# A change to a kernel

A Trainium2 kernel in raw Bass. Each change is traced through the code before it is run; then its result is given, and at the end why.

## The inputs

From the reference program:

~~~python
kernel_name = 'mk_prb_d1_jaxref_r8_b42707'
_drawn_inputs = setup_inputs
def setup_inputs(seed: int=0):
    np.random.seed(seed)
    _w = jnp.asarray
    def _L0_attn_setup():
        import jax, jax.numpy as jnp
        import numpy as np
        B, T, D, R = (4, 256, 128, 32)
        key = jax.random.key(seed)
        kx, ku = jax.random.split(key)
        x = jax.random.normal(kx, (B, T, D), dtype=jnp.float32)
        U = jax.random.normal(ku, (D, R), dtype=jnp.float32) * 0.05
        return {'x': x, 'U': U}
    _L0_attn_in = _L0_attn_setup()
    def _L0_ffn_setup():
        import jax, jax.numpy as jnp
        import numpy as np
        B, S, H = (4, 256, 128)
        E, K = (8, 2)
        I_R, I_S = (4 * H, 8 * H)
        CAP_FACTOR = 1.25
        SCALE = 1.0
        key = jax.random.key(seed)
        ks = jax.random.split(key, 9)
        std = 0.02
        return {'x': jax.random.normal(ks[0], (B, S, H), jnp.float32), 'router_w': std * jax.random.normal(ks[1], (E, H), jnp.float32), 'rg': std * jax.random.normal(ks[2], (E, H, I_R), jnp.float32), 'ru': std * jax.random.normal(ks[3], (E, H, I_R), jnp.float32), 'rd': std * jax.random.normal(ks[4], (E, I_R, H), jnp.float32), 'sg': std * jax.random.normal(ks[5], (H, I_S), jnp.float32), 'su': std * jax.random.normal(ks[6], (H, I_S), jnp.float32), 'sd': std * jax.random.normal(ks[7], (I_S, H), jnp.float32)}
    _L0_ffn_in = _L0_ffn_setup()
    _d = {'L0_attn_x': _L0_attn_in['x'], 'L0_attn_U': _L0_attn_in['U'], 'L0_ffn_router_w': _L0_ffn_in['router_w'], 'L0_ffn_rg': _L0_ffn_in['rg'], 'L0_ffn_ru': _L0_ffn_in['ru'], 'L0_ffn_rd': _L0_ffn_in['rd'], 'L0_ffn_sg': _L0_ffn_in['sg'], 'L0_ffn_su': _L0_ffn_in['su'], 'L0_ffn_sd': _L0_ffn_in['sd']}
    _x0 = _d['L0_attn_x']
    _d['L0_attn_x'] = jax.random.normal(jax.random.fold_in(jax.random.key(seed), 1), (4, 512, 128), dtype=_x0.dtype)
    del _x0
    return _d
def setup_inputs(seed=0):
    import zlib
    import numpy as np
    out = dict(_drawn_inputs(seed))
    spreads = {}
    factors = {'L0_attn_U': 8.0,
     'L0_ffn_router_w': 8.0,
     'L0_ffn_rg': 8.0,
     'L0_ffn_ru': 8.0,
     'L0_ffn_rd': 8.0,
     'L0_ffn_sg': 6.802,
     'L0_ffn_su': 6.762,
     'L0_ffn_sd': 6.765}
    for name, (base, spread) in spreads.items():
        noise = np.random.default_rng([zlib.crc32(name.encode()), seed]).standard_normal(out[name].shape)
        drawn = base * np.exp(spread * noise) if base else spread * noise
        out[name] = jnp.asarray(drawn.astype(out[name].dtype))
    for name, factor in factors.items():
        out[name] = (out[name] * factor).astype(out[name].dtype)
    return out
~~~

## The kernel

This version passes the check below. Parts that the changes do not touch are left out, as marked.

~~~python
from contextlib import ExitStack
import concourse.bass as bass
from concourse import mybir
ALU = mybir.AluOpType
ACT = mybir.ActivationFunctionType
AX_X = mybir.AxisListType.X
F32 = mybir.dt.float32
F32R = mybir.dt.float32r
BF16 = mybir.dt.bfloat16
I32 = mybir.dt.int32
P = 128
LN_EPS = 1e-5
# ... lines 13 to 15 left out
def moe_attention_kernel(nc, x_in, U_in, rw_in, rg_in, ru_in, rd_in, sg_in, su_in, sd_in, out):
    B, S, D = x_in.shape
    R = U_in.shape[1]
    E, _, IR = rg_in.shape
    IS = sg_in.shape[1]
    assert D == P and S == 512 and R == 32 and TOP_K == 2
    T = B * S
    NT = T // P
    TG = S // P
# ... lines 25 to 37 left out
    ON_DVE = [TG // 2] + [TG - 1] * (B - 1)
    WIDE = range(1, EARLY)
    NR = slice(3 * R, 3 * R + 4)
# ... lines 41 to 47 left out
    at = {chunk: q for q, chunk in enumerate(ORDER)}
# ... lines 49 to 68 left out
    def width(q):
        return S if ORDER[q][0] == "block" else CAP
# ... lines 71 to 79 left out
    with ExitStack() as ctx:
        def sb(name, shape, dt=F32):
            return ctx.enter_context(nc.sbuf_tensor(name, shape, dt))
        def sem(name):
            return ctx.enter_context(nc.semaphore(name))
# ... lines 85 to 92 left out
        fill = sb("fill", [P, RW])
        minus_ones = sb("minus_ones", [P, P])
        tri = sb("tri", [P, P], BF16)
        ones_bf = sb("ones_bf", [P, P], BF16)
        ones_f = sb("ones_f", [P, P])
        e_ids = sb("e_ids", [P, E])
        e_ids_i = sb("e_ids_i", [P, E], I32)
        from_lo = sb("from_lo", [P, 1])
        minus_lo = sb("minus_lo", [P, 1])
        first_two = sb("first_two", [P, 1])
        last_two = sb("last_two", [P, 1])
        seg = sb("seg", [P, E * NT])
        place_i = sb("place_i", [P, NT], I32)
        place = sb("place", [P, 2, NT])
        later = sb("later", [P, NT])
# ... lines 108 to 114 stand in the diff
        U_raw = sb("U_raw", [P, R])
        U_hi = sb("U_hi", [P, 3, R], F32R)
        U_lo = sb("U_lo", [P, 3, R], F32R)
        yL = sb("yL", [P, T], F32R)
        yR = sb("yR", [P, T], F32R)
        rden = sb("rden", [P, NT])
        stats = sb("stats", [P, NT, 6])
        mv = sb("mv", [P, NT, 2])
        ve = sb("ve", [P, 2, NT])
        root = sb("root", [P, 2, NT])
        nw_a = sb("nw_a", [P, 2, NT])
        nw_b = sb("nw_b", [P, 2, NT])
        nw_c = sb("nw_c", [P, 2, NT])
        rstd = sb("rstd", [P, 2, NT])
        nmr = sb("nmr", [P, NT])
# ... lines 130 to 163 left out
        def down_weights_of(e):
            s = e % RD
            if s < 2:
                return rd_hi[:, s, :, :], rd_lo[:, s, :, :]
            return rd_more[:, s - 2, 0, :, :], rd_more[:, s - 2, 1, :, :]
        xg = sb("xg", [P, XB, 3, RW])
        xgT_hi = sb("xgT_hi", [P, 2, CAP], F32R)
        xgT_lo = sb("xgT_lo", [P, 2, CAP], F32R)
        silu = sb("silu", [P, 2, S])
        hid_s = sb("hid_s", [P, CS, S])
        hid_hi = sb("hid_hi", [P, PARTS, S], F32R)
        hid_lo = sb("hid_lo", [P, PARTS, S], F32R)
        assert CS == 2 * TG and B % 2 == 0
        assert CS * D + 2 * CR * D <= T
        sd_hi, sd_lo = [t[:, 0:CS * D].rearrange("p (c d) -> p c d", c=CS) for t in (yL, yR)]
# ... lines 179 to 190 stand in the diff
        with ExitStack() as room:
            routed = room.enter_context(nc.sbuf_tensor("routed", [P, 2, NT, D], F32))
        bank = [ctx.enter_context(nc.psum_tensor(f"bank{i}", [P, 512], F32)) for i in range(8)]
        gate_b = [bank[0], bank[2], bank[4]]
        up_b = [bank[1], bank[3], bank[5]]
        up_ring = [bank[1], bank[3], bank[4]]
# ... lines 197 to 202 stand in the diff
            return gate_b[bank_set(q)]
        def up_bank(q):
            return up_b[bank_set(q)] if q < FIRST else up_ring[(q - FIRST) % 3]
        rw_ps = turn_b[1][:, 2 * P:2 * P + E]
        assert 4 * E == P // B
        lg_ps = bank[5][:, 0:NT * E]
        rank_cols = slice(NT * 2 * E, NT * 3 * E)
        rank_ps = bank[5][:, rank_cols].rearrange("p (e t) -> p e t", e=E)
        tot_ps = bank[5][:, NT * 3 * E:NT * 4 * E]
        x_in_s = [sem(f"x_loaded{g}") for g in range(B)]
        rw_loaded, U_loaded = sem("rw_loaded"), sem("U_loaded")
        sw_loaded = [sem(f"sw_loaded{h}") for h in range(3)]
        sd_loaded = sem("sd_loaded")
        ew_loaded = [sem(f"ew_loaded{i}") for i in range(2)]
        rd_loaded = [sem(f"rd_loaded{i}") for i in range(2)]
# ... lines 218 to 220 left out
        scattered = sem("scattered")
# ... lines 222 to 228 left out
        fill_set, fill_zeroed = sem("fill_set"), sem("fill_zeroed")
        ones_set = sem("ones_set")
        wgt_ready = sem("wgt_ready")
        dve_const = sem("dve_const")
        dve_step = sem("dve_step")
        ve_ready = sem("ve_ready")
        root_ready = sem("root_ready")
        rstd_ready, nmr_ready = sem("rstd_ready"), sem("nmr_ready")
        xn_ready = sem("xn_ready")
        xn_ready_act = sem("xn_ready_act")
        rwT_zeroed = sem("rwT_zeroed")
        rwT_turned, rwT_hi_s, rwT_ready = sem("rwT_turned"), sem("rwT_hi_s"), sem("rwT_ready")
        U_hi_s, U_ready = sem("U_hi_s"), sem("U_ready")
        xnT_turned, xnT_hi_s, xnT_ready = sem("xnT_turned"), sem("xnT_hi_s"), sem("xnT_ready")
# ... lines 243 to 248 stand in the diff
        pos_ready = sem("pos_ready")
        slots_ready = sem("slots_ready")
        places_ready = sem("places_ready")
        score_done, prob_ready = sem("score_done"), sem("prob_ready")
        att_done, att_added = sem("att_done"), sem("att_added")
        sw_hi_s, sw_ready, sw_ready_dve = sem("sw_hi_s"), sem("sw_ready"), sem("sw_ready_dve")
        ew_hi_s, ew_split_dve, ew_split_pool = sem("ew_hi_s"), sem("ew_split_dve"), sem("ew_split_pool")
        rd_hi_s, rd_split_dve, rd_split_pool = sem("rd_hi_s"), sem("rd_split_dve"), sem("rd_split_pool")
        xg_turned, xg_hi_s, xg_ready = sem("xg_turned"), sem("xg_hi_s"), sem("xg_ready")
        gate_done, chunk_done = sem("gate_done"), sem("chunk_done")
        silu_ready, hid_ready = sem("silu_ready"), sem("hid_ready")
        first_down, end_down, turned = sem("first_down"), sem("end_down"), sem("turned")
        sd_hi_s, sd_split = sem("sd_hi_s"), sem("sd_split")
        hid_hi_s, hid_split, parts_used = sem("hid_hi_s"), sem("hid_split"), sem("parts_used")
# ... lines 263 to 275 left out
        block = ctx.enter_context(nc.Block())
        @block.sync
        def _(sp):
# ... lines 279 to 290 left out
            def load_x(g):
                sp.dma_start(acc[:, TG * g:TG * g + TG, :], x_v[g]).then_inc(x_in_s[g], 16)
            def load_shared(h, first, last):
                cols = slice(2 * P * first, 2 * P * last)
                sp.dma_start(sw_raw[:, 0, cols], sg_in[:, cols]).then_inc(sw_loaded[h], 16)
                sp.dma_start(sw_raw[:, 1, cols], su_in[:, cols]).then_inc(sw_loaded[h], 16)
# ... lines 297 to 332 left out
            def load_routed(k):
                for g in range(B):
                    sp.dma_start(routed[:, k, TG * g:TG * g + TG, :].rearrange("p t d -> p (t d)"), routed_v[k, g]
# ... lines 336 to 359 left out
            for g in range(B - 1):
                sp.wait_ge(summed, B + g + 1)
                sp.dma_start(out_v[g], acc[:, TG * g:TG * g + TG, :]).then_inc(out_written, 16)
            for h in range(2):
                sp.wait_ge(block_added, B + h)
                sp.dma_start(out_v[B - 1][:, 2 * h:2 * h + 2, :],
                             acc[:, TG * (B - 1) + 2 * h:TG * (B - 1) + 2 * h + 2, :]).then_inc(out_written, 16)
            sp.wait_ge(out_written, 16 * (B + 1))
        @block.gpsimd
        def _(pool):
# ... lines 370 to 374 left out
            G = nc.gpsimd
            G.iota(fill[:, 1:2].bitcast(I32), pattern=[[0, 1]], base=2 * T, channel_multiplier=0
                   ).then_inc(fill_set, 1)
            G.memset(minus_ones[:, :], -1.0)
            after(G.memset(ones_f[:, :], 1.0))
            G.affine_select(out=ident[:, :], in_=ones_f[:, :], compare_op=ALU.is_equal,
                            fill=0.0, base=0, pattern=[[-1, P]], channel_multiplier=1)
            G.affine_select(out=tri[:, :], in_=minus_ones[:, :], compare_op=ALU.is_ge,
                            fill=0.0, base=0, pattern=[[-1, P]], channel_multiplier=1)
            G.iota(place_i[:, :], pattern=[[1, NT]], base=0, channel_multiplier=NT)
            G.iota(slot0_i[:, :, :], pattern=[[CAP, E], [0, NT]], base=0, channel_multiplier=0)
            G.iota(e_ids_i[:, :], pattern=[[1, E]], base=0, channel_multiplier=0).then_inc(ids_set, 1)
            K0 = 3 * R
            G.affine_select(out=first_two[:, :], in_=ones_f[:, 0:1], compare_op=ALU.is_ge,
                            fill=0.0, base=K0 + 1, pattern=[[0, 1]], channel_multiplier=-1)
            G.affine_select(out=last_two[:, :], in_=ones_f[:, 0:1], compare_op=ALU.is_ge,
                            fill=0.0, base=-(K0 + 2), pattern=[[0, 1]], channel_multiplier=1)
            after(G.affine_select(out=from_lo[:, :], in_=minus_ones[:, 0:1], compare_op=ALU.is_ge,
                                  fill=0.0, base=-(K0 + 1), pattern=[[0, 1]], channel_multiplier=1))
            G.affine_select(out=minus_lo[:, :], in_=from_lo[:, :], compare_op=ALU.is_ge,
                            fill=0.0, base=K0 + 2, pattern=[[0, 1]], channel_multiplier=-1)
            G.affine_select(out=seg[:, :].rearrange("p (e t) -> p e t", e=E),
# ... lines 397 to 399 left out
            pool.wait_ge(consts, 1)
            G.memset(xg[TAIL:P, :, 2, :], 0.0).then_inc(xg_padded, 1)
            pool.wait_ge(xg_padded, 1)
            def split_shared(i):
                cols = slice(2 * P * i, 2 * P * (i + 1))
                pool.wait_ge(sw_hi_s, i + 1)
                G.tensor_tensor(sw_lo[:, :, cols], sw_raw[:, :, cols], sw_hi[:, :, cols].bitcast(F32),
                                ALU.subtract).then_inc(sw_ready, 1)
            split_shared(0)
            split_shared(1)
            pool.wait_ge(xnT_turned, 2)
            pool.wait_ge(U_hi_s, 1)
            for j in range(3):
                last = G.tensor_tensor(U_lo[:, j, :], U_raw[:, :], U_hi[:, j, :].bitcast(F32), ALU.subtract)
# ... lines 414 to 419 stand in the diff
            pool.wait_ge(row2_copied, 16)
            pool.wait_ge(wgt_ready, 1)
            pool.wait_ge(places_ready, 1)
            pool.wait_ge(slots_ready, 1)
            for t in range(NT):
                for k, row in enumerate((row1, row2)):
                    G.indirect_dma_start(
                        slots_dram, bass.IndirectOffsetOnAxis(slot_i[:, k, t:t + 1], 0), row[:, t, 0:RW], None,
                        bounds_check=E * CAP - 1, oob_is_err=False).then_inc(scattered, 16)
            def split_weights(e):
                pool.wait_ge(ew_hi_s, 2 * (e + 1))
                hi, lo = weights_of(e)
                G.tensor_tensor(lo, ew_raw[:, e % 2, :, :], hi.bitcast(F32), ALU.subtract).then_inc(ew_split_pool, 1)
            def split_down_weights(e):
                pool.wait_ge(rd_hi_s, e + 1)
                hi, lo = down_weights_of(e)
                G.tensor_tensor(lo, rd_raw[:, e % 2, :, :], hi.bitcast(F32), ALU.subtract).then_inc(rd_split_pool, 1)
            def write_routed(e):
                pool.wait_ge(eo_ready, e + 1)
                for r in range(3):
                    n = P if r < 2 else TAIL
                    G.indirect_dma_start(
# ... lines 442 to 452 left out
        def _(act):
            C = nc.scalar
            def root_of(gs):
                ts = slice(TG * gs[0], TG * (gs[-1] + 1))
                act.wait_ge(ve_ready, pass_of[gs[0]] + 1)
                C.activation(root[:, :, ts], ve[:, :, ts], ACT.Sqrt, scale=0.25).then_inc(root_ready, 1)
            def normalize(g):
                act.wait_ge(nmr_ready, pass_of[g] + 1)
                for t in range(TG * g + ON_DVE[g], TG * g + TG):
                    last = C.activation(xn[:, t, :], acc[:, t, :], ACT.Identity, bias=nmr[:, t:t + 1],
                                        scale=rstd[:, 0, t:t + 1])
                last.then_inc(xn_ready_act, 1)
            def turned_hi(g):
                act.wait_ge(xnT_turned, g + 1)
                C.copy(xnT_hi[:, S * g:S * g + S], turn_b[g % 2][:, :]).then_inc(xnT_hi_s, 1)
            def y_hi(g):
                cols = slice(S * g, S * g + S)
# ... lines 470 to 484 stand in the diff
                             bias=first_two[NR, 0:1], scale=last_two[NR, 0:1]).then_inc(yL_ready, 1)
            def exps(b):
                for j in range(TG):
                    t = TG * b + j
                    act.wait_ge(score_done, t + 1)
                    if j == 0 and b >= 2:
                        act.wait_ge(att_done, 2 * (b - 1))
                    C.activation(probs[:, b % 2, j, :], bank[j][:, :], ACT.Exp, scale=2.0
                                 ).then_inc(prob_ready, 1)
            def silu_chunk(q):
                act.wait_ge(gate_done, q + 1)
                if q >= 2:
                    act.wait_ge(hid_ready, q - 1)
                n = width(q)
                C.activation(silu[:, q % 2, 0:n], gate_bank(q)[:, 0:n], ACT.Silu).then_inc(silu_ready, 1)
            def split_hi(q):
# ... lines 501 to 504 left out
                C.copy(hid_hi[:, w % PARTS, 0:n], up_bank(q)[:, 0:n]).then_inc(hid_hi_s, 1)
            def copy_out(job):
# ... lines 507 to 509 left out
                C.copy(turned_out[:, 0:width(q)], sums_b[:, 0:width(q)]).then_inc(out_copied, 1)
            def round_weights(e, w):
                if w == 0:
# ... lines 513 to 515 left out
                    elif e >= 3:
                        act.wait_ge(att_done, 2 * B)
                C.copy(weights_of(e)[0][:, w, :], ew_raw[:, e % 2, w, :]).then_inc(ew_hi_s, 1)
            def round_down_weights(e):
# ... lines 520 to 522 left out
                elif e >= 2:
                    act.wait_ge(y_ready, B)
                    act.wait_ge(lg_done, 1)
                C.copy(down_weights_of(e)[0], rd_raw[:, e % 2, :, :]).then_inc(rd_hi_s, 1)
            def slots_hi(e):
# ... lines 528 to 530 left out
                C.copy(xgT_hi[:, e % 2, :], turn_b[0][:, 0:CAP]).then_inc(xg_hi_s, 1)
            def round_shared(i):
                cols = slice(2 * P * i, 2 * P * (i + 1))
                act.wait_ge(sw_loaded[min(i, 2)], 32)
                C.copy(sw_hi[:, :, cols], sw_raw[:, :, cols]).then_inc(sw_hi_s, 1)
# ... lines 536 to 541 left out
            C.copy(rwT[:, B - 1, 0:E], rw_ps).then_inc(rwT_hi_s, 1)
            round_shared(1)
            act.wait_ge(U_loaded, 16)
            for j in range(3):
                last = C.copy(U_hi[:, j, :], U_raw[:, :])
            last.then_inc(U_hi_s, 1)
            root_of(PASSES[1])
            silu_chunk(0)
            round_shared(2)
            normalize(1)
            silu_chunk(1)
            normalize(2)
            turned_hi(1)
            normalize(3)
            turned_hi(2)
            silu_chunk(2)
            turned_hi(3)
            round_shared(3)
            silu_chunk(3)
            silu_chunk(4)
            act.wait_ge(lgT_done, B)
            C.copy(lgT[:, :], bank[4][:, :]).then_inc(lgT_copied, 1)
# ... lines 564 to 590 stand in the diff
                if job_after(q) is not None:
                    copy_out(job_after(q))
                silu_chunk(q)
                if q == CLOSE:
                    copy_out(len(JOBS) - 1)
                if q - 1 in nth_split:
                    split_hi(q - 1)
                if kind == "block" and i == WIDE[0]:
                    if c == 0:
                        round_down_weights(0)
                    elif c in (1, 2):
                        round_weights(1, c - 1)
                    elif c == 3:
                        round_down_weights(1)
                    elif c in (4, 5):
                        round_weights(2, c - 4)
                    elif c == 6:
                        round_down_weights(2)
                elif kind == "block" and i == EARLY - 1:
                    if c < 2:
                        round_weights(3, c)
                    elif c == 2:
                        round_down_weights(3)
                    elif c in (3, 4):
                        round_weights(4, c - 3)
                    elif c == 6:
                        slots_hi(0)
                elif kind == "expert":
                    if c == 1 and i + 1 < E:
                        slots_hi(i + 1)
                    if c in (0, 1) and i >= 1 and i + EW - 1 < E:
                        round_weights(i + EW - 1, c)
                    if c == 3 and i >= 1 and i + RD - 1 < E:
                        round_down_weights(i + RD - 1)
        @block.vector
        def _(dve):
            steps = [0]
            V = nc.vector
            def mark(ins):
                steps[0] += 1
                ins.then_inc(dve_step, 1)
            def settle():
                dve.wait_ge(dve_step, steps[0])
            def then(ins):
                mark(ins)
# ... lines 636 to 642 stand in the diff
            dve.wait_ge(ids_set, 1)
            V.tensor_copy(e_ids[:, :], e_ids_i[:, :])
            V.tensor_copy(place[:, 0, :], place_i[:, :])
            then(V.tensor_copy(slot0[:, :, :], slot0_i[:, :, :]))
            V.tensor_scalar(place[:, 1, :], place[:, 0, :], float(T), None, ALU.add)
            V.tensor_scalar(slot_end[:, :, :], slot0[:, :, :], float(CAP), None, ALU.add)
            by_row = ident[:, :].rearrange("p (g i e) -> p g i e", g=B, e=E)
            V.tensor_tensor(fold[:, :, :], by_row[:, :, 0, :], by_row[:, :, 1, :], ALU.add
                            ).then_inc(dve_const, 1)
            def stats_of(g):
                dve.wait_ge(x_in_s[g], 16)
                for t in range(TG * g, TG * g + TG):
                    last = V.bn_stats(stats[:, t, :], acc[:, t, :])
                mark(last)
            def variances_of(gs):
                settle()
                ts = slice(TG * gs[0], TG * (gs[-1] + 1))
# ... lines 660 to 665 left out
            def rstd_of(gs):
                ts = slice(TG * gs[0], TG * (gs[-1] + 1))
# ... lines 668 to 677 left out
            def normalize(g):
                for t in range(TG * g, TG * g + ON_DVE[g]):
                    last = V.tensor_scalar(xn[:, t, :], acc[:, t, :], mv[:, t, 0:1], rstd[:, 0, t:t + 1],
                                           ALU.subtract, ALU.mult)
                last.then_inc(xn_ready, 1)
            def turned_lo(g):
                cols = slice(S * g, S * g + S)
                dve.wait_ge(xnT_hi_s, g + 1)
                V.tensor_tensor(xnT_lo[:, cols], turn_b[g % 2][:, :], xnT_hi[:, cols].bitcast(F32),
                                ALU.subtract).then_inc(xnT_ready, 1)
# ... lines 688 to 690 left out
            def route_logits():
                dve.wait_ge(lg_done, 1)
                then(V.tensor_tensor(z[:, :, :].rearrange("p (g j) e -> p j g e", g=B),
                                     lg_ps.rearrange("p (j g e) -> p j g e", j=TG, g=B),
                                     rms[:, :].rearrange("p (g j o) -> p j g o", g=B, o=1
                                                         ).to_broadcast([P, TG, B, E]), ALU.mult))
                mark(V.tensor_reduce(m1[:, :], z[:, :, :], AX_X, ALU.max))
            def route_best():
                settle()
                then(V.tensor_tensor(z2[:, :, :], z[:, :, :], per_token(m1[:, :]), ALU.subtract))
# ... lines 701 to 730 left out
            def route_slots():
# ... lines 732 to 734 left out
                V.tensor_tensor(pos[:, :, :], incl[:, :, :], rank_ps, ALU.add).then_inc(pos_ready, 1)
                dve.wait_ge(pos_ready, 1)
                then(V.tensor_tensor(over[:, :, :], pos[:, :, :], slot_end[:, :, :], ALU.is_ge))
                then(V.scalar_tensor_tensor(out=flat(slot[:, :, :]), in0=flat(over[:, :, :]),
                                            scalar=float(2 * NO_SLOT), in1=flat(pos[:, :, :]),
                                            op0=ALU.mult, op1=ALU.add))
                for k in range(2):
                    last = V.tensor_tensor(pick[:, k, :, :], chosen[:, k, :, :],
                                           slot[:, :, :].rearrange("p e t -> p t e"), ALU.mult)
                then(last)
                then(V.tensor_reduce(slot_f[:, :, :], pick[:, :, :, :], AX_X, ALU.add))
                V.tensor_scalar(slot_i[:, :, :], slot_f[:, :, :], float(NO_SLOT), None, ALU.min
                                ).then_inc(slots_ready, 1)
            def route_weights():
                dve.wait_ge(e2_ready, 1)
                then(V.tensor_scalar(e2p[:, :], e2[:, :], 1.0, None, ALU.add))
                then(V.reciprocal(row1[:, :, 0], e2p[:, :]))
# ... lines 752 to 767 stand in the diff
                                first_two[NR, 0:1], last_two[NR, 0:1], ALU.mult, ALU.add).then_inc(y_ready, 1)
            def add_attention(b, h):
                dve.wait_ge(att_done, 2 * b + h + 1)
                o = down_b[h][:, 0:2 * (D + 1)].rearrange("p (r c) -> p r c", r=2)
                t = TG * b + 2 * h
                then(V.reciprocal(rden[:, t:t + 2], o[:, :, D]))
                for r in range(2):
                    last = V.scalar_tensor_tensor(out=acc[:, t + r, :], in0=o[:, r, 0:D],
                                                  scalar=rden[:, t + r:t + r + 1], in1=acc[:, t + r, :],
                                                  op0=ALU.mult, op1=ALU.add)
                last.then_inc(att_added, 1)
            def mult_chunk(q):
                kind, i, c = ORDER[q]
                n, up = width(q), up_bank(q)
# ... lines 782 to 785 left out
            def split_lo(q):
                w, n = nth_split[q], width(q)
                dve.wait_ge(hid_hi_s, w + 1)
                V.tensor_tensor(hid_lo[:, w % PARTS, 0:n], up_bank(q)[:, 0:n],
                                hid_hi[:, w % PARTS, 0:n].bitcast(F32), ALU.subtract).then_inc(hid_split, 1)
            def split_weights(e, w):
                dve.wait_ge(ew_hi_s, 2 * e + w + 1)
                hi, lo = weights_of(e)
                V.tensor_tensor(lo[:, w, :], ew_raw[:, e % 2, w, :], hi[:, w, :].bitcast(F32), ALU.subtract
                                ).then_inc(ew_split_dve, 1)
            def split_down_weights(e):
                dve.wait_ge(rd_hi_s, e + 1)
                hi, lo = down_weights_of(e)
                V.tensor_tensor(lo, rd_raw[:, e % 2, :, :], hi.bitcast(F32), ALU.subtract).then_inc(rd_split_dve, 1)
            def slots_lo(e):
                dve.wait_ge(xg_hi_s, e + 1)
                V.tensor_tensor(xgT_lo[:, e % 2, :], turn_b[0][:, 0:CAP],
                                xgT_hi[:, e % 2, :].bitcast(F32), ALU.subtract).then_inc(xg_ready, 1)
            def block_sum(b):
# ... lines 805 to 807 left out
                else:
                    dve.wait_ge(turned, JOBS.index(("block", b)) + 1)
                    dve.wait_ge(att_added, 2 * (b + 1))
                    source = turn_b[1]
                a = acc[:, TG * b:TG * b + TG, :].rearrange("p t d -> p (t d)")
                V.tensor_tensor(a, source[:, :], a, ALU.add).then_inc(block_added, 1)
            def expert_out(e):
# ... lines 815 to 817 left out
                V.tensor_tensor(eo[:, e % 2, :, :], turn_b[1][:, 0:3 * D].rearrange("p (r d) -> p r d", r=3),
                                xg[:, e % XB, :, 0:1].to_broadcast([P, 3, D]), ALU.mult).then_inc(eo_ready, 1)
            def end_block_sum(h):
                dve.wait_ge(end_down, h + 1)
                t = TG * (B - 1) + 2 * h
                a = acc[:, t:t + 2, :].rearrange("p t d -> p (t d)")
                V.tensor_tensor(a, (turn_b[0], sums_b)[h][:, 0:2 * D], a, ALU.add).then_inc(block_added, 1)
            def add_routed(k, g):
# ... lines 826 to 828 left out
                ts = slice(TG * g, TG * g + TG)
# ... lines 830 to 842 left out
            V.tensor_tensor(rwT[:, B - 1, E:2 * E], rw_ps, rwT[:, B - 1, 0:E].bitcast(F32), ALU.subtract
# ... lines 844 to 847 left out
            V.tensor_tensor(sw_lo[:, :, third], sw_raw[:, :, third], sw_hi[:, :, third].bitcast(F32), ALU.subtract
# ... lines 849 to 859 left out
            mark(V.tensor_tensor(rms[:, :], std[:, :], rstd[:, 1, :], ALU.mult))
            mult_chunk(3)
            mult_chunk(4)
            settle()
            route_logits()
            route_best()
            route_first()
            route_next()
            route_second()
            mult_chunk(5)
            route_chosen()
            route_places()
            mult_chunk(6)
            mult_chunk(7)
# ... lines 874 to 886 stand in the diff
            add_attention(0, 1)
            for b in range(1, B):
                add_attention(b, 0)
                add_attention(b, 1)
                if b == B - 2:
                    dve.wait_ge(sd_hi_s, 1)
                    V.tensor_tensor(sd_lo, sd[:, :, :], sd_hi.bitcast(F32), ALU.subtract).then_inc(sd_split, 1)
            for q in range(FIRST, len(ORDER)):
                kind, i, c = ORDER[q]
                if q == at["block", B - 1, 0]:
                    dve.wait_ge(block_added, 1)
                mult_chunk(q)
                if q - 1 in nth_split:
                    split_lo(q - 1)
                if q == CLOSE:
                    expert_out(E - 1)
                elif job_after(q) is not None:
# ... lines 904 to 908 left out
                if kind == "block" and i == WIDE[0]:
                    if c < 2:
                        split_weights(0, c)
                    elif c == 2:
                        split_down_weights(0)
                    elif c in (3, 4):
                        split_weights(1, c - 3)
                    elif c == 5:
# ... lines 917 to 919 left out
                elif kind == "block" and i == EARLY - 1:
                    if c == 0:
                        split_down_weights(2)
                    elif c in (1, 2):
                        split_weights(3, c - 1)
                    elif c == 3:
                        split_down_weights(3)
                    elif c in (4, 5):
                        split_weights(4, c - 4)
                    elif c == 6:
                        slots_lo(0)
                elif kind == "expert" and c == 1 and i + 1 < E:
                    slots_lo(i + 1)
                elif kind == "block" and i == B - 1 and c >= CS - 3:
# ... lines 934 to 942 left out
        def _(pe):
            M = nc.tensor.matmul
            def parts(o, w_hi, w_lo, m_hi, m_lo):
                M(o, w_hi, m_hi, start=True, stop=False)
                M(o, w_hi, m_lo, start=False, stop=False)
                return M(o, w_lo, m_hi, start=False, stop=True)
            def warm(n):
                with pe.Fori(0, n, 5):
                    for _ in range(5):
                        M(bank[0][:, 0:P], ones_bf[:, :], ones_bf[:, :], start=True, stop=True)
            def turn(g):
# ... lines 954 to 957 left out
                elif g >= 2:
                    pe.wait_ge(xnT_ready, g - 1)
                for j in range(TG):
                    last = nc.tensor.transpose(turn_b[g % 2][:, P * j:P * j + P], xn[:, TG * g + j, :],
                                               ident[:, :])
                last.then_inc(xnT_turned, 1)
            def logits(g):
                pe.wait_ge(xnT_ready, g + 1)
                pe.wait_ge(silu_ready, 3)
                cols = slice(S * g, S * g + S)
                w = rwT[:, B - 1 - g:2 * B - 1 - g, :].rearrange("p b c -> p (b c)")
                M(bank[4][:, :], w, xnT_hi[:, cols], start=(g == 0), stop=False)
                M(bank[4][:, :], w, xnT_lo[:, cols], start=False, stop=(g == B - 1)).then_inc(lgT_done, 1)
            def fold_logits():
                pe.wait_ge(lgT_copied, 1)
                pe.wait_ge(hid_ready, 3)
                for j in range(TG):
                    last = M(lg_ps[:, B * E * j:B * E * (j + 1)], lgT[:, P * j:P * j + P],
                             fold[:, :, :].rearrange("p g e -> p (g e)"), start=True, stop=True)
                last.then_inc(lg_done, 1)
            def project(g):
# ... lines 979 to 992 stand in the diff
                pe.wait_ge(yL_ready, b + 1)
                for j in range(TG):
                    if b == 0:
                        pe.wait_ge(hid_ready, CS)
                    else:
                        pe.wait_ge(prob_ready, TG * (b - 1) + j + 1)
                    M(bank[j][:, :], yL[0:3 * R + 4, S * b + P * j:S * b + P * j + P],
                      yR[0:3 * R + 4, S * b:S * b + S], start=True, stop=True).then_inc(score_done, 1)
            def attend(b, h):
                pe.wait_ge(prob_ready, TG * (b + 1))
                if b >= 1:
                    pe.wait_ge(att_added, 2 * (b - 1) + h + 1)
# ... lines 1005 to 1011 stand in the diff
                                 probs[:, b % 2, j, P * i:P * i + P], xn_ones[:, TG * b + j, :],
                                 start=(j == 0), stop=(j == TG - 1))
                last.then_inc(att_done, 1)
            def ranks():
                pe.wait_ge(sel_ready, 1)
                s = sel[:, :, :].rearrange("p t e -> p e t")
                M(rank_ps, tri[:, :], s, start=True, stop=False)
                M(rank_ps, ones_f[0:1, :], slot0[0:1, :, :], start=False, stop=True)
                M(tot_ps.rearrange("p (e t) -> p e t", e=E), ones_bf[:, :], s, start=True, stop=True).then_inc(rank_done, 1)
            def up_chunk(q, w_hi, w_lo, m_hi, m_lo, between=None):
                n, up = width(q), up_bank(q)
                before = q - 3 if q < 5 else q - 2
                if q >= 3:
                    pe.wait_ge(silu_ready, before + 1)
                parts(gate_bank(q)[:, 0:n], w_hi(0), w_lo(0), m_hi, m_lo).then_inc(gate_done, 1)
# ... lines 1027 to 1031 left out
                elif q < FIRST + 2:
                    pe.wait_ge(hid_ready, FIRST)
                elif q == FIRST + 2:
                    pe.wait_ge(att_added, 2 * B - 1)
                elif q - 3 in nth_split:
# ... lines 1037 to 1039 left out
                parts(up[:, 0:n], w_hi(1), w_lo(1), m_hi, m_lo).then_inc(chunk_done, 1)
            def first_chunk():
                w_hi, w_lo = sw_hi[:, :, 0:P], sw_lo[:, :, 0:P]
                m_hi, m_lo = xnT_hi[:, 0:S], xnT_lo[:, 0:S]
# ... lines 1044 to 1046 left out
                M(gate, w_hi[:, 0, :], m_hi, start=True, stop=False)
                M(up, w_hi[:, 1, :], m_hi, start=True, stop=False)
                pe.wait_ge(sw_ready, 1)
                M(gate, w_lo[:, 0, :], m_hi, start=False, stop=False)
                M(up, w_lo[:, 1, :], m_hi, start=False, stop=False)
                pe.wait_ge(xnT_ready, 1)
                M(gate, w_hi[:, 0, :], m_lo, start=False, stop=True).then_inc(gate_done, 1)
                M(up, w_hi[:, 1, :], m_lo, start=False, stop=True).then_inc(chunk_done, 1)
            def up_of_block(b, c, between=None):
# ... lines 1056 to 1058 left out
                elif b == 0:
                    pe.wait_ge(sw_ready, min(c // 2 + 1, 3))
                up_chunk(at["block", b, c], lambda m: sw_hi[:, m, P * c:P * c + P],
                         lambda m: sw_lo[:, m, P * c:P * c + P],
                         xnT_hi[:, S * b:S * b + S], xnT_lo[:, S * b:S * b + S], between)
            def down_tile(o, i, cs=range(CS)):
                for c in cs:
                    last = M(o, hid_s[:, c, P * i:P * i + P], sd[:, c, :],
                             start=(c == 0), stop=(c == CS - 1))
                return last
            def down_first_block(tiles):
                if 0 in tiles:
                    pe.wait_ge(lgT_copied, 1)
                    pe.wait_ge(sd_loaded, 16)
                    pe.wait_ge(hid_ready, CS)
                for i in tiles:
                    last = down_tile(down_b[0][:, D * i:D * i + D], i)
                if TG - 1 in tiles:
                    last.then_inc(first_down, 1)
            def down_end_block():
                b = B - 1
                first, second = turn_b[0], sums_b
# ... lines 1081 to 1090 left out
            def down_chunk(q):
# ... lines 1092 to 1103 left out
                elif c == 0:
                    pe.wait_ge(out_copied, job)
                pe.wait_ge(hid_split, w + 1)
                M(sums_b[:, 0:n], w_hi, hid_hi[:, w % PARTS, 0:n], start=(c == 0), stop=False)
                M(sums_b[:, 0:n], w_hi, hid_lo[:, w % PARTS, 0:n], start=False, stop=False)
                M(sums_b[:, 0:n], w_lo, hid_hi[:, w % PARTS, 0:n], start=False, stop=close).then_inc(parts_used, 1)
            def turn_out(job):
                pe.wait_ge(out_copied, job + 1)
                if job == 0:
                    pe.wait_ge(y_ready, B)
# ... lines 1114 to 1119 left out
                for i in range(TG if JOBS[job][0] == "block" else 3):
                    last = nc.tensor.transpose(turn_b[1][:, P * i:P * i + P],
                                               turned_out[:, P * i:P * i + P], ident[:, :])
                last.then_inc(turned, 1)
            def turn_slots(e):
                pe.wait_ge(xg_loaded[e % XB], 32 * (e // XB + 1))
                if e == 0:
                    pe.wait_ge(y_ready, B)
                else:
                    pe.wait_ge(xg_ready, e)
                for r in range(3):
                    last = nc.tensor.transpose(turn_b[0][:, P * r:P * r + P], xg[:, e % XB, r, 2:RW], ident[:, :])
# ... lines 1132 to 1142 left out
            pe.wait_ge(rw_loaded, 16)
            nc.tensor.transpose(rw_ps, rw_raw[:, :], ident[0:E, 0:E]).then_inc(rwT_turned, 1)
            warm(10)
            first_chunk()
            up_of_block(0, 1)
            up_of_block(0, 2)
            up_of_block(0, 3, between=lambda: turn(1))
            up_of_block(0, 4, between=lambda: turn(2))
            turn(3)
            pe.wait_ge(rwT_ready, 1)
            for g in range(B):
                logits(g)
            pe.wait_ge(U_ready, 1)
            project(0)
            pe.wait_ge(dve_const, 1)
# ... lines 1158 to 1181 stand in the diff
                    up_of_block(i, c, (lambda: down_chunk(END)) if q == CLOSE else None)
                else:
                    up_of_expert(i, c)
                for p in chunks_down(q):
                    down_chunk(p)
                if q == CLOSE:
                    turn_out(len(JOBS) - 1)
                elif job_after(q) is not None:
                    turn_out(job_after(q))
                if (kind, i, c) == ("block", EARLY - 1, 5):
                    turn_slots(0)
                elif kind == "expert" and c == 0 and i + 1 < E:
                    turn_slots(i + 1)
            down_end_block()
_INS = ['L0_attn_x', 'L0_attn_U', 'L0_ffn_router_w', 'L0_ffn_rg', 'L0_ffn_ru', 'L0_ffn_rd',
# ... lines 1197 to 1216 left out
~~~

## The check

Each version is built for the chip and then run in the instruction-level simulator with its race detector on. The run must end, and the outputs must be finite and agree with the reference within bounds. A version can fail by a data race, a semaphore race, a deadlock, NaN or inf, wrong values, a read of memory that it has not written, or a refusal by the build. The simulator fills memory that was never written with NaN and refuses most reads of bytes that still belong to an earlier tile.

## Change 1, to the kernel above

~~~diff
--- before.py
+++ after.py
@@ -108,7 +108,7 @@
         slot0_i = sb("slot0_i", [P, E, NT], I32)
         slot0 = sb("slot0", [P, E, NT])
         slot_end = sb("slot_end", [P, E, NT])
-        half = sb("half", [R, 4])
+        half = sb("half", [2 * R, P], F32R)
         rw_raw = sb("rw_raw", [E, D])
         rwT = sb("rwT", [P, 2 * B - 1, P // B], F32R)
         fold = sb("fold", [P, B, E])
@@ -179,12 +179,13 @@
         rd_hi, rd_lo = [t[:, CS * D:CS * D + 2 * CR * D].rearrange("p (s c d) -> p s c d", s=2, c=CR)
                         for t in (yL, yR)]
         turned_out = sb("turned_out", [P, S])
+        lgT = turned_out
         eo = sb("eo", [P, 2, 3, D])
         with ExitStack() as room:
             probs = room.enter_context(nc.sbuf_tensor("probs", [P, 2, TG, S], F32))
-            ysq = room.enter_context(nc.sbuf_tensor("ysq", [R, 2, S], F32))
+            ysq = room.enter_context(nc.sbuf_tensor("ysq", [2 * R, 2, S], F32))
+            ysq_parts = room.enter_context(nc.sbuf_tensor("ysq_parts", [2 * R, 2, S], F32R))
             norm_parts = room.enter_context(nc.sbuf_tensor("norm_parts", [P, S], F32R))
-            lgT = room.enter_context(nc.sbuf_tensor("lgT", [P, S], F32))
         with ExitStack() as room:
             ew_more = room.enter_context(nc.sbuf_tensor("ew_more", [P, 2, 2, 2, IR], F32R))
             rd_more = room.enter_context(nc.sbuf_tensor("rd_more", [P, 2, 2, CR, D], F32R))
@@ -197,6 +198,7 @@
         down_b = [bank[4], bank[5]]
         sums_b = bank[5]
         turn_b = [bank[6], bank[7]]
+        y_b = [bank[6], bank[7], bank[5], bank[6]]
         def bank_set(q):
             return q if q < 3 else (q - 3) % 2 if q < FIRST else (q - FIRST) % 2
         def gate_bank(q):
@@ -243,6 +245,8 @@
         lgT_done, lgT_copied, lg_done = sem("lgT_done"), sem("lgT_copied"), sem("lg_done")
         y_done, y_hi_s, y_ready = sem("y_done"), sem("y_hi_s"), sem("y_ready")
         ysq_ready, n_done, nhi_ready = sem("ysq_ready"), sem("n_done"), sem("nhi_ready")
+        ysq_hi_s, ysq_split_pool, ysq_split_dve = sem("ysq_hi_s"), sem("ysq_split_pool"), sem("ysq_split_dve")
+        y_lo_s = sem("y_lo_s")
         norm_split, yL_ready = sem("norm_split"), sem("yL_ready")
         e2_asked, e2_ready = sem("e2_asked"), sem("e2_ready")
         sel_ready, rank_done = sem("sel_ready"), sem("rank_done")
@@ -414,6 +418,11 @@
             last.then_inc(U_ready, 1)
             pool.wait_ge(xnT_turned, B)
             split_shared(3)
+            for g in range(2):
+                pool.wait_ge(ysq_hi_s, g + 1)
+                G.tensor_tensor(ysq_parts[R:2 * R, g, :], ysq[R:2 * R, g, :],
+                                ysq_parts[R:2 * R, g, :].bitcast(F32), ALU.subtract).then_inc(ysq_split_pool, 1)
+                pool.wait_ge(ysq_split_pool, g + 1)
             pool.wait_ge(slots_emptied, 16)
             pool.wait_ge(xn_ready, B)
             pool.wait_ge(xn_ready_act, B)
@@ -470,15 +479,18 @@
                 act.wait_ge(y_done, g + 1)
                 if g >= 2:
                     act.wait_ge(n_done, g - 1)
-                C.activation(ysq[:, g % 2, :], turn_b[g % 2][0:R, :], ACT.Square).then_inc(ysq_ready, 1)
-                C.copy(yL[0:3 * R, cols], turn_b[g % 2][0:3 * R, :])
-                C.copy(yR[0:3 * R, cols], turn_b[g % 2][0:3 * R, :]).then_inc(y_hi_s, 1)
+                C.activation(ysq[:, g % 2, :], y_b[g][0:2 * R, :], ACT.Square).then_inc(ysq_ready, 1)
+                C.copy(yL[0:3 * R, cols], y_b[g][0:3 * R, :])
+                C.copy(yR[0:3 * R, cols], y_b[g][0:3 * R, :]).then_inc(y_hi_s, 1)
+            def ysq_hi(g):
+                act.wait_ge(ysq_ready, g + 1)
+                C.copy(ysq_parts[:, g % 2, :], ysq[:, g % 2, :]).then_inc(ysq_hi_s, 1)
             def n_hi(g):
                 act.wait_ge(n_done, g + 1)
                 if g > 0:
                     act.wait_ge(y_ready, g)
                     act.wait_ge(yL_ready, g)
-                C.copy(norm_parts[NR, :], turn_b[g % 2][NR, :]).then_inc(nhi_ready, 1)
+                C.copy(norm_parts[NR, :], y_b[g][NR, :]).then_inc(nhi_ready, 1)
             def n_left(g):
                 act.wait_ge(norm_split, g + 1)
                 C.activation(yL[NR, S * g:S * g + S], norm_parts[NR, :].bitcast(F32), ACT.Identity,
@@ -564,27 +576,31 @@
             y_hi(0)
             y_hi(1)
             silu_chunk(5)
-            n_hi(0)
             silu_chunk(6)
             silu_chunk(7)
+            ysq_hi(0)
+            ysq_hi(1)
             act.wait_ge(e2_asked, 1)
             C.activation(e2[:, :], m2[:, :], ACT.Exp).then_inc(e2_ready, 1)
+            y_hi(2)
+            ysq_hi(2)
+            n_hi(0)
             n_left(0)
             n_hi(1)
-            y_hi(2)
             exps(0)
             n_left(1)
             n_hi(2)
             y_hi(3)
+            ysq_hi(3)
             exps(1)
             n_left(2)
             n_hi(3)
+            exps(2)
             n_left(3)
-            exps(2)
+            exps(3)
             round_weights(0, 0)
             round_weights(0, 1)
             act.wait_ge(sd_loaded, 16)
-            exps(3)
             C.copy(sd_hi, sd[:, :, :]).then_inc(sd_hi_s, 1)
             for q in range(FIRST, len(ORDER)):
                 kind, i, c = ORDER[q]
@@ -636,7 +652,7 @@
                 settle()
             V.memset(fill[:, 0:1], 0.0)
             V.memset(fill[:, 2:RW], 0.0).then_inc(fill_zeroed, 1)
-            V.memset(half[:, :], -0.5)
+            V.memset(half[:, :].bitcast(F32), -0.5)
             V.memset(rwT[:, :, :].bitcast(F32), 0.0).then_inc(rwT_zeroed, 1)
             V.memset(ones_bf[:, :], 1.0).then_inc(ones_set, 1)
             V.memset(row1[:, :, RW:RW + 1], 1.0)
@@ -752,16 +768,20 @@
                 V.tensor_tensor(row2[:, :, 0], row1[:, :, 0], e2[:, :], ALU.mult).then_inc(wgt_ready, 1)
             def y_lo(g):
                 cols = slice(S * g, S * g + S)
-                ps = turn_b[g % 2]
+                ps = y_b[g]
                 dve.wait_ge(y_hi_s, g + 1)
                 V.tensor_tensor(yR[R:2 * R, cols], ps[R:2 * R, :], yL[R:2 * R, cols].bitcast(F32),
                                 ALU.subtract)
                 V.tensor_tensor(yL[2 * R:3 * R, cols], ps[2 * R:3 * R, :],
-                                yR[2 * R:3 * R, cols].bitcast(F32), ALU.subtract)
+                                yR[2 * R:3 * R, cols].bitcast(F32), ALU.subtract).then_inc(y_lo_s, 1)
+            def ysq_lo(g):
+                dve.wait_ge(ysq_hi_s, g + 1)
+                V.tensor_tensor(ysq_parts[R:2 * R, g % 2, :], ysq[R:2 * R, g % 2, :],
+                                ysq_parts[R:2 * R, g % 2, :].bitcast(F32), ALU.subtract).then_inc(ysq_split_dve, 1)
             def n_lo(g):
                 dve.wait_ge(nhi_ready, g + 1)
                 V.scalar_tensor_tensor(out=norm_parts[NR, :], in0=norm_parts[NR, :].bitcast(F32),
-                                       scalar=minus_lo[NR, 0:1], in1=turn_b[g % 2][NR, :],
+                                       scalar=minus_lo[NR, 0:1], in1=y_b[g][NR, :],
                                        op0=ALU.mult, op1=ALU.add).then_inc(norm_split, 1)
                 dve.wait_ge(norm_split, g + 1)
                 V.tensor_scalar(yR[NR, S * g:S * g + S], norm_parts[NR, :].bitcast(F32),
@@ -874,13 +894,15 @@
             route_slots()
             route_weights()
             y_lo(0)
+            y_lo(1)
             n_lo(0)
-            y_lo(1)
+            ysq_lo(2)
             n_lo(1)
+            y_lo(2)
             block_sum(0)
             dve.wait_ge(block_added, 1)
-            y_lo(2)
             n_lo(2)
+            ysq_lo(3)
             y_lo(3)
             add_attention(0, 0)
             n_lo(3)
@@ -979,14 +1001,20 @@
                 cols = slice(S * g, S * g + S)
                 if g < 2:
                     pe.wait_ge(xnT_ready, B + g - 1)
+                elif g == 2:
+                    pe.wait_ge(pos_ready, 1)
                 else:
-                    pe.wait_ge(y_ready, g - 1)
-                parts(turn_b[g % 2][0:3 * R, :], U_hi[:, :, :].rearrange("p j r -> p (j r)"),
+                    pe.wait_ge(y_ready, 1)
+                parts(y_b[g][0:3 * R, :], U_hi[:, :, :].rearrange("p j r -> p (j r)"),
                       U_lo[:, :, :].rearrange("p j r -> p (j r)"), xnT_hi[:, cols], xnT_lo[:, cols]
                       ).then_inc(y_done, 1)
             def norms(g):
-                pe.wait_ge(ysq_ready, g + 1)
-                M(turn_b[g % 2][NR, :], half[:, :], ysq[:, g % 2, :], start=True, stop=True
+                if g < 2:
+                    pe.wait_ge(ysq_split_pool, g + 1)
+                else:
+                    pe.wait_ge(ysq_split_dve, g - 1)
+                pe.wait_ge(y_lo_s, g + 1)
+                M(y_b[g][:, :], half[:, :], ysq_parts[:, g % 2, :], start=True, stop=True
                   ).then_inc(n_done, 1)
             def scores(b):
                 pe.wait_ge(y_ready, b + 1)
@@ -1005,7 +1033,7 @@
                 elif h == 0:
                     pe.wait_ge(block_added, 1)
                 else:
-                    pe.wait_ge(pos_ready, 1)
+                    pe.wait_ge(y_ready, 3)
                 for i in range(2 * h, 2 * h + 2):
                     for j in range(TG):
                         last = M(down_b[h][:, (D + 1) * (i % 2):(D + 1) * (i % 2 + 1)],
@@ -1158,24 +1186,26 @@
             fold_logits()
             project(1)
             up_of_block(0, 5)
-            norms(0)
             for c in range(6, CS):
                 up_of_block(0, c)
             ranks()
+            down_first_block([0])
+            project(2)
+            down_first_block([1])
+            norms(0)
+            down_first_block([2])
             norms(1)
-            down_first_block(range(0, TG - 1))
-            project(2)
+            project(3)
             scores(0)
-            down_first_block(range(TG - 1, TG))
+            down_first_block([TG - 1])
             norms(2)
-            project(3)
             for b in range(B):
+                attend(b, 0)
                 if b + 1 < B:
                     scores(b + 1)
-                attend(b, 0)
+                attend(b, 1)
                 if b == 0:
                     norms(3)
-                attend(b, 1)
             for q in range(FIRST, len(ORDER)):
                 kind, i, c = ORDER[q]
                 if kind == "block":
~~~

### Trace

1. Hunks in order.
- `half` goes from [R,4] F32 to [2R,P] F32R.
- `lgT` becomes an alias of `turned_out`. `ysq` grows to 2R rows. `ysq_parts` [2R,2,S] F32R is new in the probs room.
- `y_b` = banks 6, 7, 5, 6 replaces `turn_b[g % 2]`.
- New semaphores: `ysq_hi_s`, `ysq_split_pool`, `ysq_split_dve`, `y_lo_s`.
- Pool splits ysq for g=0,1; DVE splits it for g=2,3 (`ysq_lo`).
- ACT: `y_hi` squares 64 rows, `ysq_hi` is new, calls are reordered, and `exps(3)` precedes `round_weights(0, ·)`.
- DVE: `half` memset goes through a bitcast, `y_lo` increments `y_lo_s`, and calls are reordered.
- PE: waits of `project` change, `norms` writes all 128 rows, `attend(0,1)` waits `y_ready` 3, and calls are reordered.

2. Arithmetic of the norm. `U_hi[:, j, :]` for j=0..2 are copies of one U, so PSUM rows 0:32 and 32:64 both hold y. Square gives y² twice. `ysq_hi` rounds all 64 rows; the subtract leaves the rounding remainder in rows 32:64. `M(y_b[g][:, :], half, ysq_parts)` has K=64, M=128, N=512 and sums hi+lo times -0.5, which is the old -½|y|² on every output row, NR included. The value is right, and -0.5 is exact in any rounding.

3. Operand legality. 512 fp32 columns fill one bank. Pool touches only `ysq` and `ysq_parts` in SBUF, both inputs starting at partition 32. `ysq_lo` on DVE likewise keeps both SBUF inputs in one quadrant. In place, each element is read and written at the same address, with no shift. A memset through `.bitcast(F32)` feeding an F32R matmul operand also occurs for the zero blocks of `rwT` that `logits` reads. Is `half` filled before `norms(0)`? DVE issues the memset before the `dve_const` increment, which PE waits for before `project(1)`. Closed.

4. Full-bank `norms`: does it overwrite y while somebody reads it? The y readers are the three ACT ops of `y_hi` and the two of `y_lo`. `pe.wait_ge(y_lo_s, g + 1)` follows the last `y_lo` op, which itself waited on `y_hi_s`, incremented by the last `y_hi` op. The Trainium skill's PSUM page describes ScalarE and VectorE queues as strict FIFO, so the earlier reads come first. The bank × quadrant collision rule is met too, since all readers are finished.

5. Bank 5 under `project(2)`. Earlier contents: the up product of chunk 2, whose reader is finished at `hid_ready` 3, which `fold_logits` waits for; then `lg_ps`, `rank_ps`, `tot_ps`. `pos_ready` fires on the DVE op that reads `rank_ps`; `lg_ps` was read earlier on that queue. The `tot_ps` reader is in unprinted lines; the printed `incl` is an input of that same add, which fits a reader before it. Next user of bank 5 is `attend(0,1)`: `y_ready` 3 comes from `n_lo(2)`, after its bank read and, through `nhi_ready` 3, after `n_hi(2)`. `down_first_block` writes bank 4, so it does not meet y.

6. Bank 6 under `project(3)`. `y_ready` 1 comes from `n_lo(0)`, behind `n_hi(0)`. Both readers of n(0) are finished. Bank 7 is used by y(1) only, and `turn_out(0)` waits `y_ready` B. `turn_slots(0)` waits the same for bank 6.

7. Slot reuse of ysq. `y_hi(2)` rewrites `ysq[:,0]` after `n_done` ≥ 1; norms(0) waited on `ysq_split_pool` 1, so Pool's read is over. `ysq_hi(2)` rewrites `ysq_parts[:,0]` after the same `n_done` 1, so PE has read it. For g=3 the count is 2, symmetric. `norms(2)` and `norms(3)` wait `ysq_split_dve` 1 and 2: first and second DVE increments. Every new semaphore has one incrementing engine.

8. Does the new order deadlock? Head:
- PE runs ranks, then `down_first_block([0])`, then project(2), which needs `pos_ready` from `route_slots` on DVE; that needs only `rank_done`.
- `route_weights` needs `e2_ready`; ACT performs that Exp before `y_hi(2)`.
- DVE then does y_lo(0), y_lo(1), freeing norms(0). Pool has split after `ysq_hi(0)`.
- ACT `y_hi(2)` needs y_done 3 and n_done 1: both available.
- `n_hi(0)`, n_lo(0), n_left(0) follow. `ysq_lo(2)` needs ysq_hi_s 3, issued on ACT before `n_hi(0)`.

9. Middle:
- norms(1) needs split_pool 2 and y_lo_s 2. Then project(3) with y_ready 1, scores(0) with yL_ready 1, and the last down tile.
- DVE n_lo(1) needs nhi_ready 2, then y_lo(2), then `block_sum(0)`, whose `first_down` comes from that tile.
- norms(2) needs split_dve 1 and y_lo_s 3, both issued by DVE before `block_sum(0)`.
- ACT exps(0), n_left(1), n_hi(2), y_hi(3) (y_done 4, n_done 2), ysq_hi(3) all have producers already passed.
- DVE n_lo(2) gives y_ready 3; then ysq_lo(3), y_lo(3), `add_attention(0, 0)`, which needs attend(0,0): block_added 1 and prob_ready 4.

10. Tail:
- PE scores(1) needs y_ready 2; attend(0,1) needs y_ready 3; norms(3) needs split_dve 2 and y_lo_s 4, both issued before `add_attention(0, 0)`.
- ACT exps(1), n_left(2), n_hi(3) with n_done 4; DVE n_lo(3).
- scores(2) follows attend(1,0) (att_added 1, prob_ready 8). exps(2) needs att_done 2. n_left(3) then gives yL_ready 4 for scores(3), issued after attend(2,0) (prob_ready 12).
- exps(3) needs att_done 4, met by attend(1,1). The copy to `sd_hi` follows, so DVE's `sd_hi_s` wait in b=2 is met. No cycle.

11. `sd_hi` lies on yL columns 0:1024, read by scores(0) and scores(1). ACT writes it after exps(3), past score_done 16, so no reader remains.

12. Overlays. The room was 16+4+2+2 = 24 KiB and is now 16+4+4+2 = 26 KiB; `half` adds about 0.5 KiB. The total cannot be formed from printed lines. `rd_more` falls on the bytes of ysq and ysq_parts. ACT's `act.wait_ge(y_ready, B)` implies nhi_ready 4, hence n_done 4, so PE, Pool and DVE are past them. `ew_more` on probs keeps `att_done` 2B.

13. `lgT` in `turned_out`: is `fold_logits` finished before `copy_out` writes? `copy_out(0)` copies sums that PE makes after fold_logits. Its exact wait is unprinted, but matmuls complete in program order, so any completion from those sums covers the fold read. `lgT_copied` still orders write before read.

14. Weighing: no fault follows from the printed lines. The riskiest access is the full-bank `norms` write over live y rows, closed by `pe.wait_ge(y_lo_s, g + 1)`; next is bank 5 reuse, closed by `pe.wait_ge(pos_ready, 1)` and `pe.wait_ge(y_ready, 3)`. The residual risk is about 2.5 KiB of extra SBUF and the unprinted lines. The forecast is a pass.

Verdict before the run: it passes the check (chance of passing: 85 in 100).

### Result

The version passed the check.

## Why change 1 passed

A near version failed with a data race:

~~~text
RaceCondition: Serialization hazard (Pool instruction with Q7 core 0 reading SBUF partitions 32-47 then Pool instruction with Q7 core 2 reading SBUF partitions 32-47): the earlier instruction is Pool instruction #27 and engine Pool is only synchronized with Pool instructions through #25 when the current instruction issues; two Q7 cores both reading, or both writing, the same 16 SBUF partitions at the same time can corrupt data and hang the Pool engine (seen on trn2 hardware). Make the Pool engine wait for the earlier instruction's completion before it issues the current one.
Earlier instruction:
[cut]
~~~

From that version to this one:

~~~diff
--- before.py
+++ after.py
@@ -423,4 +423,5 @@
                 G.tensor_tensor(ysq_parts[R:2 * R, g, :], ysq[R:2 * R, g, :],
                                 ysq_parts[R:2 * R, g, :].bitcast(F32), ALU.subtract).then_inc(ysq_split_pool, 1)
+                pool.wait_ge(ysq_split_pool, g + 1)
             pool.wait_ge(slots_emptied, 16)
             pool.wait_ge(xn_ready, B)
@@ -1193,6 +1194,6 @@
             down_first_block([1])
             norms(0)
+            down_first_block([2])
             norms(1)
-            down_first_block([2])
             project(3)
             scores(0)
~~~

The most breakable place is the pair of Pool subtractions on `ysq[R:2 * R, g, :]`. With R = 32 the operand starts at partition 32, so Q7 core 0 serves 32-47. In a Pool operand starting at partition 0, core 2 serves those partitions.

Two cores must not both read, or both write, the same 16 partitions at once; that rule comes from the message. The Trainium skill's GPSIMD page supplies the ground: consecutive Pool instructions are no barrier between cores.

After the splits, `pool.wait_ge(ysq_split_pool, g + 1)` holds Pool until each is complete. The near version lacks it (the other difference is the order of two PE calls, which gives Pool no wait): core 0 read 32-47 in Pool instruction #27, and Pool was synchronized only through #25 when core 2's reader issued. #27 is likely the g = 1 split; the message names neither instruction by code.

Before the splits, another start-0 reader stands: `split_shared(3)`. `pool.wait_ge(ysq_hi_s, g + 1)` likely covers it, since ACT issues `ysq_hi(0)` after `silu_chunk(6)`, whose gate needs the weights that `split_shared(3)` makes. The wait of `up_of_block` for that chunk is partly left out.

On a chip. No chip run of this version is shown, and a pass in the simulator leaves that open.

The trace in hindsight. The forecast was right. The outcome rests on steps 4 to 10, whose bank waits and wait chains recount correctly: `norms(2)` and `norms(3)` need `ysq_split_dve` 1 and 2. Step 12's growth of the room from 24 to 26 KiB recounts too. The gap is step 3: it noted that both Pool inputs start at partition 32 but did not ask which Q7 cores serve them, and no step weighed the wait added after each Pool split, the line the near version lacks. Step 14 therefore named other accesses as riskiest. Step 5 inferred the `tot_ps` reader and step 13 the exact wait of `copy_out` from left-out lines; step 12 could not form the space total. The pass settles these doubts for the simulator and the build.

To carry over. When a change adds a Pool compute instruction on operands starting at a nonzero partition, count the Q7 cores from that start and check that Pool waits for completion between it and its Pool neighbours with another start.
